# Starting increments for semaphores whose first loop wait was for zero, across the projection, key-maximum, update, expert and combine phases

A Trainium2 kernel in raw Bass, reviewed for correctness before it was run.

## The reference

~~~python
import numpy as np
import jax
import jax.numpy as jnp
def _softmax(x, axis=-1):
    return jax.nn.softmax(x, axis=axis)
def _gelu(x):
    return jax.nn.gelu(x, approximate=True)
def _silu(x):
    return jax.nn.silu(x)
def _sigmoid(x):
    return jax.nn.sigmoid(x)
def _layernorm(x, axis=-1, eps=1e-05):
    m = jnp.mean(x, axis=axis, keepdims=True)
    v = jnp.var(x, axis=axis, keepdims=True)
    return (x - m) / jnp.sqrt(v + eps)
def _scatter_add(tgt, idx, src, axis=0):
    return tgt.at[idx].add(src)
def _segment_sum(src, seg, n):
    return jax.ops.segment_sum(src, seg, n)
kernel_name = 'mk_gps_d1_gnn_r16_40a5b1'
def setup_inputs(seed: int=0):
    np.random.seed(seed)
    _w = jnp.asarray
    def _rec_inputs():
        import jax
        import jax.numpy as jnp
        _gk = jax.random.key(seed)
        x = -0.0003713 + 1 * jax.random.normal(jax.random.fold_in(_gk, 1), (6250, 256), jnp.float32)
        src = jax.random.randint(jax.random.fold_in(_gk, 2), (100000,), 0, 6250, jnp.int32)
        dst = jax.random.randint(jax.random.fold_in(_gk, 3), (100000,), 0, 6250, jnp.int32)
        _o = jnp.argsort(dst, stable=True)
        src = src[_o]
        dst = dst[_o]
        return (x, src, dst)
    x, src, dst = _rec_inputs()
    def _L0_gnn_setup():
        import jax, jax.numpy as jnp
        import numpy as np
        N_NODES = 3125
        N_EDGES = 50000
        IN_DIM = 256
        OUT_DIM = 32
        NUM_HEADS = 8
        key = jax.random.key(seed)
        ks = jax.random.split(key, 9)
        h = jax.random.normal(ks[0], (N_NODES, IN_DIM), dtype=jnp.float32)
        src = jax.random.randint(ks[1], (N_EDGES,), 0, N_NODES, dtype=jnp.int32)
        dst = jax.random.randint(ks[2], (N_EDGES,), 0, N_NODES, dtype=jnp.int32)
        s = 1.0 / np.sqrt(IN_DIM)
        W_lin = jax.random.uniform(ks[3], (IN_DIM, IN_DIM), jnp.float32, -s, s)
        b_lin = jax.random.uniform(ks[4], (IN_DIM,), jnp.float32, -s, s)
        W_gat = jax.random.normal(ks[5], (IN_DIM, NUM_HEADS * OUT_DIM), dtype=jnp.float32) * s
        attn_l = jax.random.normal(ks[6], (NUM_HEADS, OUT_DIM), dtype=jnp.float32) * 0.1
        attn_r = jax.random.normal(ks[7], (NUM_HEADS, OUT_DIM), dtype=jnp.float32) * 0.1
        gat_bias = jnp.zeros((NUM_HEADS * OUT_DIM,), dtype=jnp.float32)
        return {'h': h, 'src': src, 'dst': dst, 'W_lin': W_lin, 'b_lin': b_lin, 'W_gat': W_gat, 'attn_l': attn_l, 'attn_r': attn_r, 'gat_bias': gat_bias}
    _L0_gnn_all = _L0_gnn_setup()
    _L0_gnn_in = {k: v for k, v in _L0_gnn_all.items() if k in ('W_lin', 'b_lin', 'W_gat', 'attn_l', 'attn_r', 'gat_bias')}
    del _L0_gnn_all
    def _L0_mix_setup():
        import jax, jax.numpy as jnp
        import numpy as np
        BN_EPS = 1e-05
        key = jax.random.key(seed)
        ks = jax.random.split(key, 4)
        B, N, D = (8, 512, 256)
        outD = 256
        s = 1.0 / np.sqrt(D)
        return {'feature': jax.random.normal(ks[0], (B, N, D), dtype=jnp.float32), 'W_qk': jax.random.normal(ks[1], (2, D, D), dtype=jnp.float32) * s, 'b_qk': jnp.zeros((2, D), dtype=jnp.float32), 'W_v': jax.random.normal(ks[2], (D, outD), dtype=jnp.float32) * s, 'b_v': jnp.zeros((outD,), dtype=jnp.float32), 'gamma': jnp.ones((D,), dtype=jnp.float32), 'beta': jnp.zeros((D,), dtype=jnp.float32)}
    _L0_mix_all = _L0_mix_setup()
    _L0_mix_in = {k: v for k, v in _L0_mix_all.items() if k in ('W_qk', 'b_qk', 'W_v', 'b_v', 'gamma', 'beta')}
    del _L0_mix_all
    def _L0_ffn_setup():
        import jax, jax.numpy as jnp
        import numpy as np
        B, S, D, F, E, K = (8, 128, 256, 1024, 8, 2)
        key = jax.random.key(seed)
        ks = jax.random.split(key, 10)
        s = 0.02
        return {'x': jax.random.normal(ks[0], (B, S, D), dtype=jnp.float32), 'Wr': jax.random.normal(ks[1], (D, E), dtype=jnp.float32) * s, 'W1s': jax.random.normal(ks[2], (D, F), dtype=jnp.float32) * s, 'b1s': jnp.zeros((F,), dtype=jnp.float32), 'W2s': jax.random.normal(ks[3], (F, D), dtype=jnp.float32) * s, 'b2s': jnp.zeros((D,), dtype=jnp.float32), 'W1p': jax.random.normal(ks[4], (E, D, F), dtype=jnp.float32) * s, 'b1p': jnp.zeros((E, F), dtype=jnp.float32), 'W2p': jax.random.normal(ks[5], (E, F, D), dtype=jnp.float32) * s, 'b2p': jnp.zeros((E, D), dtype=jnp.float32)}
    _L0_ffn_all = _L0_ffn_setup()
    _L0_ffn_in = {k: v for k, v in _L0_ffn_all.items() if k in ('Wr', 'W1s', 'b1s', 'W2s', 'b2s', 'W1p', 'b1p', 'W2p', 'b2p')}
    del _L0_ffn_all
    return {'x': x, 'src': src, 'dst': dst, 'L0_gnn_W_lin': _L0_gnn_in['W_lin'], 'L0_gnn_b_lin': _L0_gnn_in['b_lin'], 'L0_gnn_W_gat': _L0_gnn_in['W_gat'], 'L0_gnn_attn_l': _L0_gnn_in['attn_l'], 'L0_gnn_attn_r': _L0_gnn_in['attn_r'], 'L0_gnn_gat_bias': _L0_gnn_in['gat_bias'], 'L0_mix_W_qk': _L0_mix_in['W_qk'], 'L0_mix_b_qk': _L0_mix_in['b_qk'], 'L0_mix_W_v': _L0_mix_in['W_v'], 'L0_mix_b_v': _L0_mix_in['b_v'], 'L0_mix_gamma': _L0_mix_in['gamma'], 'L0_mix_beta': _L0_mix_in['beta'], 'L0_ffn_Wr': _L0_ffn_in['Wr'], 'L0_ffn_W1s': _L0_ffn_in['W1s'], 'L0_ffn_b1s': _L0_ffn_in['b1s'], 'L0_ffn_W2s': _L0_ffn_in['W2s'], 'L0_ffn_b2s': _L0_ffn_in['b2s'], 'L0_ffn_W1p': _L0_ffn_in['W1p'], 'L0_ffn_b1p': _L0_ffn_in['b1p'], 'L0_ffn_W2p': _L0_ffn_in['W2p'], 'L0_ffn_b2p': _L0_ffn_in['b2p']}
def reference(x, src, dst, L0_gnn_W_lin, L0_gnn_b_lin, L0_gnn_W_gat, L0_gnn_attn_l, L0_gnn_attn_r, L0_gnn_gat_bias, L0_mix_W_qk, L0_mix_b_qk, L0_mix_W_v, L0_mix_b_v, L0_mix_gamma, L0_mix_beta, L0_ffn_Wr, L0_ffn_W1s, L0_ffn_b1s, L0_ffn_W2s, L0_ffn_b2s, L0_ffn_W1p, L0_ffn_b1p, L0_ffn_W2p, L0_ffn_b2p):
    import jax
    import jax.numpy as jnp
    def _L0_gnn_ref(h, src, dst, W_lin, b_lin, W_gat, attn_l, attn_r, gat_bias):
        import jax, jax.numpy as jnp
        import numpy as np
        N_NODES = 3125
        N_EDGES = 50000
        IN_DIM = 256
        OUT_DIM = 32
        NUM_HEADS = 8
        N = h.shape[0]
        h = h @ W_lin + b_lin
        h_in = h
        feat = (h @ W_gat).reshape(N, NUM_HEADS, OUT_DIM)
        el = jnp.sum(feat * attn_l, axis=-1)
        er = jnp.sum(feat * attn_r, axis=-1)
        e = jax.nn.leaky_relu(el[src] + er[dst], 0.2)
        m = jax.ops.segment_max(e, dst, num_segments=N)
        m = jnp.where(jnp.isfinite(m), m, 0.0)
        e = jnp.exp(e - m[dst])
        s = jax.ops.segment_sum(e, dst, num_segments=N)
        a = e / s[dst]
        msg = feat[src] * a[:, :, None]
        out = jax.ops.segment_sum(msg, dst, num_segments=N)
        out = out.reshape(N, NUM_HEADS * OUT_DIM) + gat_bias
        out = jax.nn.leaky_relu(out, 0.01)
        return h_in + out
    def _L0_mix_ref(feature, W_qk, b_qk, W_v, b_v, gamma, beta):
        import jax, jax.numpy as jnp
        import numpy as np
        BN_EPS = 1e-05
        QK = jnp.einsum('bnd,kde->bkne', feature, W_qk) + b_qk[None, :, None, :]
        value = jnp.einsum('bnd,de->bne', feature, W_v) + b_v
        query = QK[:, 0]
        key = QK[:, 1]
        sm = jax.nn.softmax(key, axis=1)
        lam = jnp.einsum('bnd,bne->bde', sm, value)
        mean = jnp.mean(lam, axis=(0, 2), keepdims=True)
        var = jnp.var(lam, axis=(0, 2), keepdims=True)
        bn = (lam - mean) * jax.lax.rsqrt(var + BN_EPS)
        bn = bn * gamma[None, :, None] + beta[None, :, None]
        return jnp.einsum('bnd,bde->bne', query, bn)
    def _L0_ffn_ref(x, Wr, W1s, b1s, W2s, b2s, W1p, b1p, W2p, b2p):
        import jax, jax.numpy as jnp
        import numpy as np
        B, S, D, F, E, K = (8, 128, 256, 1024, 8, 2)
        gelu = lambda t: jax.nn.gelu(t, approximate=False)
        shared = gelu(x @ W1s + b1s) @ W2s + b2s
        rw = jax.nn.softmax(x @ Wr, axis=-1)
        topw, topi = jax.lax.top_k(rw, K)
        topw = topw / jnp.sum(topw, axis=-1, keepdims=True)
        mask = jnp.sum(jax.nn.one_hot(topi, E, dtype=topw.dtype) * topw[..., None], axis=-2)
        h = gelu(jnp.einsum('bsd,edf->bsef', x, W1p) + b1p)
        priv = jnp.einsum('bsef,efd->bsed', h, W2p) + b2p
        routed = jnp.einsum('bsed,bse->bsd', priv, mask)
        return shared + routed
    xn = _layernorm(x, axis=-1)
    x = x + _L0_gnn_ref(xn, src, dst, L0_gnn_W_lin, L0_gnn_b_lin, L0_gnn_W_gat, L0_gnn_attn_l, L0_gnn_attn_r, L0_gnn_gat_bias) + _L0_mix_ref(xn[None], L0_mix_W_qk, L0_mix_b_qk, L0_mix_W_v, L0_mix_b_v, L0_mix_gamma, L0_mix_beta)[0]
    x = x + _L0_ffn_ref(_layernorm(x, axis=-1)[None], L0_ffn_Wr, L0_ffn_W1s, L0_ffn_b1s, L0_ffn_W2s, L0_ffn_b2s, L0_ffn_W1p, L0_ffn_b1p, L0_ffn_W2p, L0_ffn_b2p)[0]
    return x
_drawn_inputs = setup_inputs
def setup_inputs(seed=0):
    import zlib
    import numpy as np
    out = dict(_drawn_inputs(seed))
    spreads = {'L0_gnn_gat_bias': (0.0, 0.8),
     'L0_mix_b_qk': (0.0, 0.1),
     'L0_mix_b_v': (0.0, 0.1),
     'L0_mix_gamma': (1.0, 0.2),
     'L0_mix_beta': (0.0, 0.1),
     'L0_ffn_b1s': (0.0, 0.8),
     'L0_ffn_b2s': (0.0, 0.8),
     'L0_ffn_b1p': (0.0, 0.8),
     'L0_ffn_b2p': (0.0, 0.8)}
    factors = {'L0_gnn_b_lin': 8.0,
     'L0_gnn_W_gat': 8.0,
     'L0_gnn_attn_l': 8.0,
     'L0_gnn_attn_r': 8.0,
     'L0_ffn_Wr': 8.0,
     'L0_ffn_W1s': 8.0,
     'L0_ffn_W2s': 8.0,
     'L0_ffn_W1p': 8.0,
     'L0_ffn_W2p': 8.0}
    for name, (base, spread) in spreads.items():
        noise = np.random.default_rng([zlib.crc32(name.encode()), seed]).standard_normal(out[name].shape)
        drawn = base * np.exp(spread * noise) if base else spread * noise
        out[name] = jnp.asarray(drawn.astype(out[name].dtype))
    for name, factor in factors.items():
        out[name] = (out[name] * factor).astype(out[name].dtype)
    return out
~~~

## The kernel before

This version passed the check below.

Parts that the change does not touch are left out, as marked.

~~~python
from contextlib import ExitStack
import numpy as np
import concourse.bass as bass
from concourse import mybir
F32 = mybir.dt.float32
BF16 = mybir.dt.bfloat16
I32 = mybir.dt.int32
ALU = mybir.AluOpType
ACT = mybir.ActivationFunctionType
AX = mybir.AxisListType
ds = bass.ds
IndexOn = bass.IndirectOffsetOnAxis
P = 128
N, D = 6250, 256
E = 100000
H, HD = 8, 32
X, F = 8, 1024
DK = D // P
FK = F // P
NT = -(-N // P)
LAST = N - (NT - 1) * P
NP = NT * P
STRIP = -(-E // P)
ES = STRIP * P
EL_LAST = E - (P - 1) * STRIP
COLS = 17
STEPS = STRIP // COLS
assert STEPS * COLS == STRIP and STEPS % 2 == 0
GJ = 2
GE = GJ * P
NG = E // GE + NT
NG += -NG % 4
EROWS = E + GE + P * 2
GF = D + H
CH = 512
BLK = P
NRB = (2 * N) // BLK + X
NB = NT + NRB
NB += NB % 2
SLOTS = (NB - NT) * BLK
BIG = 1.0e30
EPS = 1.0e-5
PAD_DST = 8191
CREDIT = 2
def done(t):
    return t + 1 + CREDIT
def freed(t):
    return t + 1
def each_tile(eng):
    with eng.Fori(0, NT // 2) as i:
        for b in range(2):
            yield 2 * i + b, b, P, i
    yield NT - 1, 0, LAST, NT // 2
def settle(eng, sem):
    eng.sem_inc(sem, 1)
class Chain:
    def __init__(self, eng, sem, start=0):
        self.eng, self.sem, self.start, self.n = eng, sem, start, 0
    def __call__(self, ins):
        ins.then_inc(self.sem, 1)
        self.n += 1
        self.eng.wait_ge(self.sem, self.start + self.n)
class Kernel:
    def __init__(self, nc, ins, out):
        self.nc, self.ins, self.out = nc, ins, out
        self.stack = ExitStack()
        self.names = {}
        self.passed = self.stack.enter_context(nc.semaphore("waits_passed"))
        nc_ = nc
        d = lambda name, shape, dt=F32: nc_.dram_tensor(name, shape, dt).ap()
        self.feat_d = d("feat_rows", (N, D))
        self.el_d = d("el_rows", (N, H))
        self.scan_d = d("scan_rows", (ES, H))
        self.fill_d = d("fill_rows", (ES + NP, 2 * H))
        self.edge_d = d("edge_rows", (EROWS, H + 2))
        self.table_d = d("group_table", (2, 512), I32)
        self.x2_d = d("x2_rows", (NP, D))
        self.x2n_d = d("x2n_rows", (N, D))
        self.token_d = d("slot_tokens", (NB * BLK + 2 * NP, 1), I32)
        self.block_d = d("block_table", (1, 2 * P), I32)
        self.y_d = d("expert_rows", (NB * BLK, D))
    def sem(self, name):
        return self.stack.enter_context(self.nc.semaphore(name))
    def sb(self, stack, name, shape, dt=F32):
        return stack.enter_context(self.nc.sbuf_tensor(self.unique(name), shape, dt))
    def ps(self, stack, name, shape, dt=F32):
        return stack.enter_context(self.nc.psum_tensor(self.unique(name), shape, dt))
    def unique(self, name):
        self.names[name] = self.names.get(name, 0) + 1
        return name if self.names[name] == 1 else f"{name}_{self.names[name]}"
def prepare(k):
    nc, ins = k.nc, k.ins
    st = ExitStack()
    sb = lambda *a: k.sb(st, *a)
    w_gat = sb("w_gat", [P, DK, D])
    ext = sb("w_ext", [P, DK, D + 2 * H])
# ... lines 97 to 108 left out
    with nc.Block() as block:
        @block.sync
        def _(sp):
# ... lines 112 to 124 left out
            for a in range(0, w, 2048):
                m = min(2048, w - a)
                sp.dma_start(fr[:, a:a + m], zeros[:, 0:m]).then_inc(s_z, 16)
                n += 1
            tk = k.token_d[0:NB * BLK, :].rearrange("(p c) o -> p (c o)", p=P)
            sp.dma_start(tk, zeros[:, 0:NB].bitcast(I32)).then_inc(s_z, 16)
            sp.wait_ge(s_z, 1 + 16 * (n + 1))
        @block.gpsimd
        def _(pool):
# ... lines 134 to 140 left out
            link(pool.affine_select(out=k.upper[:, :], in_=k.upper[:, :], compare_op=ALU.is_gt, fill=0.0,
                                    base=0, pattern=[[1, P]], channel_multiplier=-1))
            link(pool.memset(k.ones[:, :], 1.0))
            link(pool.memset(k.eps[:, :], EPS))
            link(pool.iota(idx[:, :], [[1, P]], base=0, channel_multiplier=0))
# ... lines 146 to 185 left out
def project(k):
# ... lines 187 to 190 left out
    stats, mv, sd, rs = (sb(n, [P, 2, w]) for n, w in (("stats", 6), ("mv", 2), ("sd", 1), ("rs", 1)))
    xt = sb("xT_stage", [P, 2, DK, P])
    pt = [k.ps(st, f"pT{b}", [P, 512]) for b in range(2)]
    pf = [k.ps(st, f"pF{b}", [P, 512]) for b in range(2)]
    x_in = [k.sem(f"p1_x_in{b}") for b in range(2)]
    stored = [k.sem(f"p1_stored{b}") for b in range(2)]
    (mv_done, sd_done, xn_done, keep_done, tr_done, xt_done, xtk_done, feat_done, fs_done, er_done, own, z) = (
        k.sem("p1_" + n) for n in ("mv", "sd", "xn", "xn_kept", "transposed", "xT", "xT_kept", "feat", "fs",
                                   "er", "dve", "zero"))
    with nc.Block() as block:
        @block.sync
        def _(sp):
            for t, b, rows, i in each_tile(sp):
                sp.wait_ge(xn_done, freed(t))
                sp.dma_start(xs[:rows, b, :], ins["x"][ds(t * P, rows), :]).then_inc(x_in[b], 16)
        @block.gpsimd
        def _(pool):
            pool.sem_inc(keep_done, CREDIT)
            pool.memset(k.er[:, :, :], 0.0).then_inc(z, 1)
            for t, b, rows, i in each_tile(pool):
                pool.wait_ge(xn_done, done(t))
                pool.tensor_copy(k.xn[:rows, ds(t, 1), :], xn[:rows, b:b + 1, :]).then_inc(keep_done, 1)
                pool.wait_ge(fs_done, done(t))
                pool.dma_start(k.feat_d[ds(t * P, rows), :], fs[:rows, b, 0:D]).then_inc(stored[b], 16)
                pool.dma_start(k.el_d[ds(t * P, rows), :], fs[:rows, b, D:D + H]).then_inc(stored[b], 16)
            for b in range(2):
                pool.wait_ge(stored[b], 32 * (NT // 2 + 1 - b))
        @block.vector
        def _(dve):
            dve.sem_inc(xn_done, CREDIT)
            dve.sem_inc(fs_done, CREDIT)
            for t, b, rows, i in each_tile(dve):
                link = Chain(dve, own, 2 * t)
                dve.wait_ge(x_in[b], 16 * i + 16)
                link(dve.bn_stats(stats[:rows, b, :], xs[:rows, b, :]))
                settle(dve, k.passed)
                dve.bn_aggr(mv[:rows, b, :], stats[:rows, b, :]).then_inc(mv_done, 1)
                dve.wait_ge(sd_done, t + 1)
                link(dve.reciprocal(rs[:rows, b, :], sd[:rows, b, :]))
                dve.wait_ge(keep_done, freed(t))
                dve.wait_ge(tr_done, freed(t))
                dve.tensor_scalar(xn[:rows, b, :], xs[:rows, b, :], mv[:rows, b, 0:1], rs[:rows, b, :],
                                  ALU.subtract, ALU.mult).then_inc(xn_done, 1)
                dve.wait_ge(feat_done, done(t))
                dve.wait_ge(stored[b], 32 * i)
                dve.wait_ge(er_done, freed(t))
                dve.tensor_tensor(fs[:rows, b, :], pf[b][:rows, 0:D + 2 * H], k.b_feat[:rows, :],
                                  ALU.add).then_inc(fs_done, 1)
        @block.scalar
        def _(act):
            act.sem_inc(xt_done, CREDIT)
            act.sem_inc(xtk_done, CREDIT)
            act.sem_inc(er_done, CREDIT)
            act.wait_ge(z, 1)
            for t, b, rows, i in each_tile(act):
                act.wait_ge(mv_done, t + 1)
                nc.scalar.activation(sd[:rows, b, :], mv[:rows, b, 1:2], ACT.Sqrt,
                                     bias=k.eps[:rows, :]).then_inc(sd_done, 1)
                act.wait_ge(tr_done, done(t))
                act.wait_ge(feat_done, freed(t))
                src = pt[b][:, 0:DK * P].rearrange("p (k n) -> p k n", k=DK)[:, :, 0:rows]
                nc.scalar.activation(xt[:, b, :, 0:rows], src, ACT.Copy).then_inc(xt_done, 1)
                nc.scalar.activation(k.xnT[:, :, ds(t * P, rows)], src, ACT.Copy).then_inc(xtk_done, 1)
                act.wait_ge(fs_done, done(t))
# ... lines 255 to 274 left out
def collect(k):
# ... lines 276 to 286 left out
    NC = -(-N // CH)
    kmax = sb("key_max_chunks", [P, DK, NC])
    nb = sb("exp_bias", [P, 3, DK])
    es = sb("expT_stage", [P, 2, DK, P])
# ... lines 291 to 300 left out
    g_land = [k.sem(f"p2_gathered{b}") for b in range(2)]
    (ld, pad, z, kt_mm, key_done, kt_mx, nb_s, exp_done, et_done, e2_done, acc_done, oh_done, hist_mm, kept, own, own_p,
     own_a, tail_pe, tail_v, idx_done, sd_s) = (
        k.sem("p2_" + n) for n in ("loaded", "padded", "zeros", "keys", "keys_again", "keys_max", "bias", "exp",
                                   "exp_transposed", "exp_staged", "accumulated", "onehots", "histogram", "el_kept",
                                   "dve", "pool", "act", "tail_pe", "tail_dve", "index", "lam_sd"))
    def chunks(eng):
        with eng.Fori(0, NC - 1) as c:
            yield c, CH
        yield NC - 1, N - (NC - 1) * CH
    with nc.Block() as block:
        @block.sync
# ... lines 313 to 349 left out
                    keep(2 * i + b - 2, b, i)
                    gathers(2 * i + b, b)
            for b in range(2):
                keep(STEPS - 2 + b, b, STEPS // 2)
        @block.vector
        def _(dve):
            link = Chain(dve, own)
            link(dve.memset(dst_i[:, :], PAD_DST))
            dve.sem_inc(pad, 1)
            link(dve.memset(zf[:, :], 0.0))
            link(dve.memset(zb[:, :], 0.0))
            dve.sem_inc(z, 1)
            dve.wait_ge(ld, 16 * 11)
            link(dve.tensor_single_scalar(lo_i[:, :], dst_i[:, :], P - 1, ALU.bitwise_and))
            link(dve.tensor_copy(lo[:, :], lo_i[:, :]))
            link(dve.tensor_single_scalar(lo_i[:, :], dst_i[:, :], 7, ALU.logical_shift_right))
            link(dve.tensor_copy(hi[:, :], lo_i[:, :]))
            for c in range(DK):
                link(dve.tensor_copy(bq_rep[:, c, :], cols[:, 0, c:c + 1].broadcast_to([P, P])))
            for c, w in chunks(dve):
                dve.wait_ge(kt_mm, c + 1)
                for m in range(DK):
                    last = dve.reduce_max(kmax[:, m, ds(c, 1)], pk[m][:, 0:w], AX.X)
                last.then_inc(kt_mx, 1)
            dve.wait_ge(kt_mx, NC)
            for m in range(DK):
                link(dve.reduce_max(nb[:, 0, m:m + 1], kmax[:, m, :], AX.X))
            link(dve.tensor_tensor(nb[:, 1, :], nb[:, 0, :], cols[:, 1, :], ALU.add))
            dve.tensor_tensor(nb[:, 2, :], cols[:, 1, :], nb[:, 1, :], ALU.subtract).then_inc(nb_s, 1)
            dve.sem_inc(e2_done, CREDIT)
            for t, b, rows, i in each_tile(dve):
                dve.wait_ge(et_done, done(t))
                dve.wait_ge(acc_done, freed(t))
                dve.tensor_copy(e2[:rows, b, :], pe_[b][:rows, 0:D]).then_inc(e2_done, 1)
            dve.sem_inc(oh_done, CREDIT)
            with dve.Fori(0, STEPS // 2) as i:
                for b in range(2):
                    s = 2 * i + b
                    dve.wait_ge(hist_mm, freed(s))
                    dve.tensor_tensor(oh_lo[:, b, :, :], k.iota[:, :].unsqueeze(1).broadcast_to([P, COLS, P]),
                                      lo[:, ds(s * COLS, COLS)].unsqueeze(2).broadcast_to([P, COLS, P]), ALU.is_equal)
                    dve.tensor_tensor(oh_hi[:, b, :, :], k.iota[:, 0:NT].unsqueeze(1).broadcast_to([P, COLS, NT]),
                                      hi[:, ds(s * COLS, COLS)].unsqueeze(2).broadcast_to([P, COLS, NT]),
                                      ALU.is_equal).then_inc(oh_done, 1)
# ... lines 394 to 423 left out
        def _(act):
            act.sem_inc(exp_done, CREDIT)
            act.wait_ge(nb_s, 1)
            for t, b, rows, i in each_tile(act):
                act.wait_ge(key_done, done(t))
                act.wait_ge(et_done, freed(t))
                for m in range(DK):
                    last = nc.scalar.activation(es[:, b, m, 0:rows], pk[b][:, m * P:m * P + rows], ACT.Exp,
                                                bias=nb[:, 2, m:m + 1])
                last.then_inc(exp_done, 1)
            act.wait_ge(tail_v, 3)
            for m in range(DK):
                last = nc.scalar.activation(rg[:, m, 0:1], mv[:, m, 1:2], ACT.Sqrt, bias=k.eps[:, :])
            last.then_inc(sd_s, 1)
        @block.tensor
        def _(pe):
            pe.wait_ge(ld, 16 * 11)
            pe.wait_ge(z, 1)
            for c, w in chunks(pe):
                pe.wait_ge(kt_mx, c)
                for m in range(DK):
                    for q in range(DK):
                        last = nc.tensor.matmul(pk[m][:, 0:w], wk[:, q, m * P:(m + 1) * P],
                                                k.xnT[:, q, ds(c * CH, w)], start=q == 0, stop=q == DK - 1)
                last.then_inc(kt_mm, 1)
            pe.wait_ge(kt_mx, NC)
            pe.sem_inc(key_done, CREDIT)
            pe.sem_inc(et_done, CREDIT)
            pe.sem_inc(acc_done, CREDIT)
            for m in range(DK):
                nc.tensor.matmul(pp[m][:, 0:D + 1], zf[:, 0:P], zf[:, 0:D + 1], start=True, stop=False)
            nc.tensor.matmul(ph[:, 0:NT], zb[:, :], zb[:, 0:NT], start=True, stop=False)
            for t, b, rows, i in each_tile(pe):
                pe.wait_ge(exp_done, freed(t))
                for m in range(DK):
                    for q in range(DK):
                        last = nc.tensor.matmul(pk[b][:, m * P:m * P + rows], wk[:, q, m * P:(m + 1) * P],
                                                k.xnT[:, q, ds(t * P, rows)], start=q == 0, stop=q == DK - 1)
                last.then_inc(key_done, 1)
                pe.wait_ge(exp_done, done(t))
                pe.wait_ge(e2_done, freed(t))
                for m in range(DK):
                    last = nc.tensor.transpose(pe_[b][:rows, m * P:(m + 1) * P], es[:, b, m, 0:rows], k.ident[:, :])
                last.then_inc(et_done, 1)
                pe.wait_ge(e2_done, done(t))
                for m in range(DK):
                    nc.tensor.matmul(pp[m][:, 0:D], e2[:rows, b, m * P:(m + 1) * P], k.xn[:rows, ds(t, 1), :],
                                     start=False, stop=False)
                    last = nc.tensor.matmul(pp[m][:, D:D + 1], e2[:rows, b, m * P:(m + 1) * P], k.ones[:rows, 0:1],
                                            start=False, stop=False)
                last.then_inc(acc_done, 1)
# ... lines 475 to 506 left out
def scan_max(k):
# ... lines 508 to 531 left out
    with nc.Block() as block:
# ... lines 533 to 562 left out
        def _(dve):
# ... lines 564 to 571 left out
            link(dve.memset(gk[:, :], 0.0))
            link(dve.tensor_tensor_scan(base[:, 1:T1], k.ones[:, 0:NT], total[:, 0:NT], 0.0, ALU.mult, ALU.add))
            link(dve.tensor_tensor(start[:, :], pa[:, 0:NT], base[:, 0:NT], ALU.add))
            dve.wait_ge(cons, 2)
# ... lines 576 to 588 left out
            link(dve.tensor_copy(gkf[:, 0:NT], gi[:, 0:NT]))
            link(dve.tensor_tensor_scan(gk[:, 1:T1], k.ones[:, 0:NT], gkf[:, 0:NT], 0.0, ALU.mult, ALU.add))
            link(dve.scalar_tensor_tensor(val[:, :], gk[:, :], -float(GE), base[:, :], ALU.mult, ALU.add))
            b3 = lambda a, n: a.unsqueeze(1).broadcast_to([P, G4, n])
# ... lines 593 to 626 left out
        def _(pe):
            nc.tensor.matmul(pa[:, 0:NT], k.upper[:, :], k.count[:, :], start=True, stop=True)
            nc.tensor.matmul(pb[:, 0:NT], k.ones[:, :], k.count[:, :], start=True, stop=True).then_inc(pe_s, 1)
            pe.wait_ge(v_s, 5)
            nc.tensor.transpose(pc[0:H, 0:P], a8[:, :], k.ident[:, :])
# ... lines 632 to 635 left out
def scan_weights(k):
# ... lines 637 to 639 left out
    R = H + 2
# ... lines 641 to 707 left out
def message(k):
# ... lines 709 to 711 left out
    U, R = 4, H + 2
# ... lines 713 to 809 left out
def update(k):
# ... lines 811 to 818 left out
    pu = [k.ps(st, f"pU{b}", [P, 512]) for b in range(2)]
    pt = [k.ps(st, f"pT{b}", [P, 512]) for b in range(2)]
    pl = [k.ps(st, f"pL{b}", [P, 512]) for b in range(2)]
    x_in = [k.sem(f"p6_x_in{b}") for b in range(2)]
    stored = [k.sem(f"p6_stored{b}") for b in range(2)]
    (ld, xt_done, mm_done, u_done, mv_done, sd_done, xn_done, tr_done, x2t_done, lg_mm, lg_done, own, z) = (
        k.sem("p6_" + n) for n in ("loaded", "xT", "products", "x2", "mv", "sd", "x2n", "transposed", "x2T",
                                   "logits_mm", "logits", "dve", "zero"))
    LINKS = 9
    with nc.Block() as block:
        @block.sync
        def _(sp):
            sp.dma_start(gb[:, :], ins["L0_gnn_gat_bias"].partition_broadcast(P)).then_inc(ld, 16)
            sp.dma_start(wr[:, :, :], ins["L0_ffn_Wr"].rearrange("(k p) n -> p k n", p=P)).then_inc(ld, 16)
            for t, b, rows, i in each_tile(sp):
                sp.wait_ge(u_done, freed(t))
                sp.dma_start(xs[:rows, b, :], ins["x"][ds(t * P, rows), :]).then_inc(x_in[b], 16)
        @block.gpsimd
        def _(pool):
            for t, b, rows, i in each_tile(pool):
                pool.wait_ge(xn_done, done(t))
                pool.dma_start(k.x2_d[ds(t * P, rows), :], x2[:rows, b, :]).then_inc(stored[b], 16)
                pool.dma_start(k.x2n_d[ds(t * P, rows), :], xn[:rows, b, :]).then_inc(stored[b], 16)
            for b in range(2):
                pool.wait_ge(stored[b], 32 * (NT // 2 + 1 - b))
        @block.vector
        def _(dve):
            dve.memset(k.logits[:, :, :], 0.0).then_inc(z, 1)
            dve.sem_inc(u_done, CREDIT)
            dve.sem_inc(xn_done, CREDIT)
            dve.wait_ge(ld, 32)
            for t, b, rows, i in each_tile(dve):
                link = Chain(dve, own, LINKS * t)
                h3 = lambda a: a.rearrange("p (h c) -> p h c", h=H)
                link(dve.tensor_scalar(s1[:rows, :].unsqueeze(1), k.agg[:rows, ds(t, 1), D:GF], 1.0e-30, None, ALU.max))
                link(dve.reciprocal(s1[:rows, :], s1[:rows, :]))
                link(dve.tensor_tensor(h3(g1[:rows, :]), k.agg[:rows, ds(t, 1), 0:D].rearrange("p a (h c) -> p (a h) c", h=H),
                                       s1[:rows, :].unsqueeze(2).broadcast_to([rows, H, HD]), ALU.mult))
                link(dve.tensor_tensor(g1[:rows, :], g1[:rows, :], gb[:rows, :], ALU.add))
                dve.wait_ge(mm_done, done(t))
                link(dve.tensor_tensor(g2[:rows, :], pu[b][:rows, 0:D], k.cb[:rows, :], ALU.add))
                link(dve.scalar_tensor_tensor(g1[:rows, :], g1[:rows, :], 0.01, g1[:rows, :], ALU.mult, ALU.max))
                dve.wait_ge(x_in[b], 16 * i + 16)
                link(dve.tensor_tensor(g2[:rows, :], g2[:rows, :], xs[:rows, b, :], ALU.add))
                dve.wait_ge(stored[b], 32 * i)
                dve.tensor_tensor(x2[:rows, b, :], g1[:rows, :], g2[:rows, :], ALU.add).then_inc(u_done, 1)
                dve.wait_ge(u_done, done(t))
                link(dve.bn_stats(stats[:rows, b, :], x2[:rows, b, :]))
                settle(dve, k.passed)
                dve.bn_aggr(mv[:rows, b, :], stats[:rows, b, :]).then_inc(mv_done, 1)
                dve.wait_ge(sd_done, t + 1)
                link(dve.reciprocal(rs[:rows, b, :], sd[:rows, b, :]))
                dve.wait_ge(tr_done, freed(t))
                dve.tensor_scalar(xn[:rows, b, :], x2[:rows, b, :], mv[:rows, b, 0:1], rs[:rows, b, :],
                                  ALU.subtract, ALU.mult).then_inc(xn_done, 1)
                assert link.n == LINKS
        @block.scalar
        def _(act):
            act.sem_inc(xt_done, CREDIT)
            act.sem_inc(x2t_done, CREDIT)
            act.sem_inc(lg_done, CREDIT)
            act.wait_ge(z, 1)
            for t, b, rows, i in each_tile(act):
                act.wait_ge(mm_done, freed(t))
# ... lines 883 to 913 left out
def route(k):
# ... lines 915 to 932 left out
    with nc.Block() as block:
# ... lines 934 to 955 left out
        def _(dve):
# ... lines 957 to 987 left out
            for e in range(X):
                link(dve.tensor_tensor_scan(tb[:, 1:T1, e], k.ones[:, 0:NT], q3[:, :, e], 0.0, ALU.mult, ALU.add))
            link(dve.tensor_scalar(nbf[:, :], tb[:, NT, :], float(BLK - 1), None, ALU.add))
            link(dve.tensor_copy(nbi[:, :], nbf[:, :]))
            link(dve.tensor_single_scalar(nbi[:, :], nbi[:, :], BLK.bit_length() - 1, ALU.logical_shift_right))
            link(dve.tensor_copy(nbf[:, :], nbi[:, :]))
            link(dve.memset(be[:, 0:1], 0.0))
            link(dve.tensor_tensor_scan(be[:, 1:X + 1], k.ones[:, 0:X], nbf[:, :], 0.0, ALU.mult, ALU.add))
            link(dve.tensor_tensor(slot[:, :, :], pr[:, 0:NT * X].rearrange("p (t e) -> p t e", e=X), tb[:, 0:NT, :], ALU.add))
            link(dve.tensor_scalar(nbf[:, :], be[:, 0:X], float(BLK), float(NT * BLK), ALU.mult, ALU.add))
            link(dve.tensor_tensor(slot[:, :, :], slot[:, :, :], nbf[:, :].unsqueeze(1).broadcast_to([P, NT, X]), ALU.add))
            for j, oh in enumerate((oh1, oh2)):
# ... lines 1000 to 1002 left out
                link(dve.tensor_scalar(spare[:, :], valid[:, :], 1.0, -1.0, ALU.subtract, ALU.mult))
                link(dve.tensor_scalar(t8[:, :, 0], node[:, :], float(NB * BLK + j * NP), None, ALU.add))
                link(dve.tensor_tensor(spare[:, :], spare[:, :], t8[:, :, 0], ALU.mult))
                link(dve.tensor_tensor(sc[j][:, :], spare[:, :], pos[:, :], ALU.add))
# ... lines 1007 to 1015 left out
        def _(pe):
            pe.wait_ge(v_s, 2)
            s2 = sel[:, :, :].rearrange("p t e -> p (t e)")
            nc.tensor.matmul(pr[:, 0:NT * X], k.upper[:, :], s2, start=True, stop=True)
            nc.tensor.matmul(pq[:, 0:NT * X], k.ones[:, :], s2, start=True, stop=True).then_inc(pe_s, 1)
    st.close()
def experts(k):
# ... lines 1023 to 1025 left out
    XA = X + 1
    w1, w2 = sb("w_up", [P, XA, DK, F]), sb("w_down", [P, XA, FK, D])
    b1, b2 = sb("b_up", [P, XA, FK]), sb("b_down_rows", [P, XA, D])
    tabs = sb("block_row", [1, 2 * P], I32)
    idx, xg = sb("token_index", [P, 2, 1], I32), sb("tokens", [P, 2, D])
    xt, hp, ht, y = (sb(n, [P, 2, w]) for n, w in (("tokensT", DK * P), ("hidden", F), ("hiddenT", FK * P), ("result", D)))
    HF = F // 2
    px = k.ps(st, "pX", [P, 512])
# ... lines 1034 to 1036 left out
    idx_in, x_in, stored = ([k.sem(f"p8_{n}{b}") for b in range(2)] for n in ("index", "tokens", "stored"))
    tab_in, sh_in, all_in, tx, xt_s, up, hp_s, th, gl, dn, y_s = (k.sem("p8_" + n) for n in (
        "table", "shared_weights", "weights", "turned", "tokensT", "up", "hidden", "hidden_turned", "gelu", "down", "result"))
    FIRST = NT // 2
    assert 2 * FIRST <= NT - 1
    def steps(eng, head, body, tail, between=None):
        head()
        for a, z in ((0, FIRST), (FIRST, NB // 2 - 1)):
            with eng.Fori(a, z) as i:
                for b in range(2):
                    body(2 * i + b, b, i)
            if between and a == 0:
                between()
        body(NB - 2, 0, NB // 2 - 1)
        tail()
    def load_weights(q, names, sem, e0, e1):
        u1, c1, d1, c2 = names
        for e in range(e0, e1):
            pick = (lambda a: a) if e0 == X else (lambda a: a[e])
            q.dma_start(w1[:, e, :, :], pick(ins[u1]).rearrange("(c p) f -> p c f", p=P)).then_inc(sem, 16)
            q.dma_start(w2[:, e, :, :], pick(ins[d1]).rearrange("(c p) n -> p c n", p=P)).then_inc(sem, 16)
            with nc.allow_non_contiguous_dma("short bias columns"):
                q.dma_start(b1[:, e, :], pick(ins[c1]).rearrange("(c p) -> p c", p=P)).then_inc(sem, 16)
            q.dma_start(b2[:, e, :], pick(ins[c2]).partition_broadcast(P)).then_inc(sem, 16)
    with nc.Block() as block:
        @block.sync
        def _(sp):
            sp.dma_start(tabs[:, :], k.block_d).then_inc(tab_in, 16)
            for b in range(2):
                sp.dma_start(idx[:, b, :], k.token_d[b * BLK:(b + 1) * BLK, :]).then_inc(idx_in[b], 16)
            load_weights(sp, ("L0_ffn_W1s", "L0_ffn_b1s", "L0_ffn_W2s", "L0_ffn_b2s"), sh_in, X, XA)
            load_weights(sp, ("L0_ffn_W1p", "L0_ffn_b1p", "L0_ffn_W2p", "L0_ffn_b2p"), all_in, 0, X)
            def store(s, b, i):
                sp.wait_ge(y_s, done(s))
                sp.dma_start(k.y_d[ds(s * BLK, BLK), :], y[:, b, :]).then_inc(stored[b], 16)
            with sp.Fori(0, NB // 2 - 1) as i:
                for b in range(2):
                    s = 2 * i + b
                    sp.wait_ge(x_in[b], 16 * i + 16)
                    sp.dma_start(idx[:, b, :], k.token_d[ds((s + 2) * BLK, BLK), :]).then_inc(idx_in[b], 16)
                    store(s, b, i)
            for b in range(2):
                store(NB - 2 + b, b, NB // 2 - 1)
            for b in range(2):
                sp.wait_ge(stored[b], 16 * (NB // 2))
        @block.gpsimd
        def _(pool):
            with pool.Fori(0, NB // 2) as i:
                for b in range(2):
                    pool.wait_ge(idx_in[b], 16 * i + 16)
                    settle(pool, k.passed)
                    pool.wait_ge(tx, 2 * i + b + 1)
                    settle(pool, k.passed)
                    pool.indirect_dma_start(xg[:, b, :], None, k.x2n_d[:, :], IndexOn(ap=idx[:, b, :], axis=0)).then_inc(x_in[b], 16)
        @block.vector
        def _(dve):
            def turn(s, b):
                dve.wait_ge(tx, done(s))
                dve.tensor_copy(xt[:, b, :], px[:, 0:DK * P]).then_inc(xt_s, 1)
            def hidden(s, b):
                dve.wait_ge(th, 2 * freed(s))
                for j in range(2):
                    dve.wait_ge(up, 2 * s + j + 1)
                    dve.tensor_copy(hp[:, b, j * HF:(j + 1) * HF], ph[j][:, :]).then_inc(hp_s, 1)
            def result(s, b, i):
                e = dve.value_load(tabs[0:1, ds(s, 1)], min_val=0, max_val=X)
                dve.wait_ge(dn, done(s))
                dve.wait_ge(stored[b], 16 * i)
                dve.tensor_tensor(y[:, b:b + 1, :], py[b][:, 0:D].unsqueeze(1), b2[:, ds(e, 1), :], ALU.add).then_inc(y_s, 1)
            def head():
                dve.sem_inc(y_s, CREDIT)
                dve.wait_ge(sh_in, 64)
                dve.wait_ge(tab_in, 16)
                turn(0, 0)
                turn(1, 1)
                hidden(0, 0)
            def body(s, b, i):
                last = isinstance(s, int)
                if not last:
                    turn(s + 2, b)
                hidden(s + 1, 1 - b)
                result(s, b, i)
            steps(dve, head, body, lambda: result(NB - 1, 1, NB // 2 - 1), lambda: dve.wait_ge(all_in, 64 * X))
        @block.scalar
        def _(act):
            def gelu(s, b):
                e = act.value_load(tabs[0:1, ds(s, 1)], min_val=0, max_val=X)
                act.wait_ge(dn, freed(s))
                for c in range(FK):
                    if c % 4 == 0:
                        act.wait_ge(th, 2 * CREDIT + 2 * s + c // 4 + 1)
                    nc.scalar.activation(ht[:, b, c * P:(c + 1) * P], pg[c // 4][:, c % 4 * P:(c % 4 + 1) * P], ACT.Gelu,
                                         bias=b1[:, ds(e, 1), c]).then_inc(gl, 1)
            act.wait_ge(sh_in, 64)
            act.wait_ge(tab_in, 16)
            steps(act, lambda: None, lambda s, b, i: gelu(s, b), lambda: gelu(NB - 1, 1), lambda: act.wait_ge(all_in, 64 * X))
        @block.tensor
        def _(pe):
            def turn(s, b, i):
                pe.wait_ge(x_in[b], 16 * i + 16)
                pe.wait_ge(xt_s, s)
                for c in range(DK):
                    last = nc.tensor.transpose(px[:, c * P:(c + 1) * P], xg[:, b, c * P:(c + 1) * P], k.ident[:, :])
                last.then_inc(tx, 1)
            def first_layer(s, b, e, j):
                pe.wait_ge(xt_s, s + 1)
                pe.wait_ge(hp_s, 2 * s)
                for c in range(DK):
                    last = nc.tensor.matmul(ph[j][:, :], xt[:, b, c * P:(c + 1) * P],
                                            w1[:, ds(e, 1), c, j * HF:(j + 1) * HF], start=c == 0, stop=c == DK - 1)
                last.then_inc(up, 1)
            def turn_hidden(s, b):
                pe.wait_ge(hp_s, 2 * s + 2)
                pe.wait_ge(gl, FK * s)
                for c in range(FK):
                    last = nc.tensor.transpose(pg[c // 4][:, c % 4 * P:(c % 4 + 1) * P], hp[:, b, c * P:(c + 1) * P], k.ident[:, :])
                    if c % 4 == 3:
                        last.then_inc(th, 1)
            def second_layer(s, b, e):
                pe.wait_ge(y_s, freed(s))
                for c in range(FK):
                    pe.wait_ge(gl, FK * s + c + 1)
                    last = nc.tensor.matmul(py[b][:, 0:D], ht[:, b, c * P:(c + 1) * P], w2[:, ds(e, 1), c, :],
                                            start=c == 0, stop=c == FK - 1)
                last.then_inc(dn, 1)
            def expert(s):
                return pe.value_load(tabs[0:1, ds(s, 1)], min_val=0, max_val=X)
            def head():
                pe.sem_inc(tx, CREDIT)
                pe.sem_inc(dn, CREDIT)
                pe.sem_inc(th, 2 * CREDIT)
                pe.wait_ge(sh_in, 64)
                pe.wait_ge(tab_in, 16)
                turn(0, 0, 0)
                turn(1, 1, 0)
                e = expert(0)
                first_layer(0, 0, e, 0)
                first_layer(0, 0, e, 1)
            def body(s, b, i):
                e0, e1 = expert(s), expert(s + 1)
                if not isinstance(s, int):
# ... lines 1178 to 1182 left out
            def tail():
                turn_hidden(NB - 1, 1)
                second_layer(NB - 1, 1, expert(NB - 1))
            steps(pe, head, body, tail, lambda: pe.wait_ge(all_in, 64 * X))
    st.close()
def combine(k):
# ... lines 1189 to 1194 left out
    picked, o_done, own = k.sem("p9_picked"), k.sem("p9_out"), k.sem("p9_dve")
    with nc.Block() as block:
        @block.sync
        def _(sp):
            for t, b, rows, i in each_tile(sp):
                sp.wait_ge(o_done, freed(t))
                sp.dma_start(base[:rows, b, :], k.x2_d[ds(t * P, rows), :]).then_inc(r_in[b], 16)
                sp.dma_start(shared[:rows, b, :], k.y_d[ds(t * P, rows), :]).then_inc(r_in[b], 16)
        @block.gpsimd
        def _(pool):
            for t, b, rows, i in each_tile(pool):
                pool.wait_ge(o_done, freed(t))
                pool.tensor_copy(idx[:, b, :, :], k.slot[:, :, ds(t, 1)]).then_inc(picked, 1)
                pool.wait_ge(picked, t + 1)
                settle(pool, k.passed)
                for j, into in enumerate((one, two)):
                    pool.indirect_dma_start(into[:, b, :], None, k.y_d[:, :], IndexOn(ap=idx[:, b, j, :], axis=0)).then_inc(y_in[b], 16)
        @block.scalar
        def _(act):
            for t, b, rows, i in each_tile(act):
                act.wait_ge(o_done, done(t))
                act.dma_start(k.out[ds(t * P, rows), :], o[:rows, b, :]).then_inc(stored[b], 16)
            for b in range(2):
                act.wait_ge(stored[b], 16 * (NT // 2 + 1 - b))
        @block.vector
        def _(dve):
            dve.sem_inc(o_done, CREDIT)
            for t, b, rows, i in each_tile(dve):
                link = Chain(dve, own, 2 * t)
                dve.wait_ge(r_in[b], 32 * i + 32)
                dve.wait_ge(stored[b], 16 * i)
                link(dve.tensor_tensor(o[:rows, b, :], base[:rows, b, :], shared[:rows, b, :], ALU.add))
                dve.wait_ge(y_in[b], 32 * i + 32)
                link(dve.scalar_tensor_tensor(o[:rows, b, :], one[:rows, b, :], k.gate[:rows, 0, ds(t, 1)], o[:rows, b, :], ALU.mult, ALU.add))
                dve.scalar_tensor_tensor(o[:rows, b, :], two[:rows, b, :], k.gate[:rows, 1, ds(t, 1)], o[:rows, b, :],
                                         ALU.mult, ALU.add).then_inc(o_done, 1)
    st.close()
def build(nc, ins, out):
    k = Kernel(nc, ins, out)
    k.outer = outer = ExitStack()
    sb = lambda *a: k.sb(outer, *a)
    k.ident, k.upper, k.ones, k.iota = (sb(n, [P, P]) for n in ("ident", "upper", "ones", "iota_row"))
    k.eps = sb("eps", [P, 1])
    k.er = sb("er", [P, NT, H])
    k.cb = sb("update_bias", [P, D])
    k.w_lin = sb("w_lin", [P, DK, D])
    k.logits, k.gate = sb("router_logits", [P, NT, X]), sb("gates", [P, 2, NT])
    k.slot = sb("slots_of_token", [P, 2, NT], I32)
    wide, edges, nodes = ExitStack(), ExitStack(), ExitStack()
    k.w_feat, k.b_feat = k.sb(wide, "w_feat", [P, DK, D + 2 * H]), k.sb(wide, "b_feat", [P, D + 2 * H])
# ... lines 1245 to 1266 left out
_INS = ['x', 'src', 'dst', 'L0_gnn_W_lin', 'L0_gnn_b_lin', 'L0_gnn_W_gat', 'L0_gnn_attn_l', 'L0_gnn_attn_r',
# ... lines 1268 to 1270 left out
def kernel(**inputs):
# ... lines 1272 to 1277 left out
    for name in _INS:
        a = _np.ascontiguousarray(inputs[name])
        arrays[f"in_{name}"] = a
        ins[name] = nc.dram_tensor(f"in_{name}", a.shape, _mybir.dt.from_np(a.dtype), kind="ExternalInput").ap()
    out = nc.dram_tensor("out_0", (N, D), _mybir.dt.float32, kind="ExternalOutput").ap()
# ... lines 1283 to 1286 left out
~~~

## The change

Several loops wait for a buffer to be free with a threshold that is zero on the first trip, such as `32 * i`, `c` or `FK * s`. This version gives each of those semaphores a starting amount and raises every matching wait by the same amount, so that no loop wait asks for zero. Compute semaphores get a `sem_inc` from the engine that increments them later. DMA semaphores get small copies from `k.ones` into rows of a scrap DRAM tensor, issued by `prime` on the same queue as the later stores.

~~~diff
--- before.py
+++ after.py
@@ -52,8 +52,13 @@
             yield 2 * i + b, b, P, i
     yield NT - 1, 0, LAST, NT // 2
 def settle(eng, sem):
     eng.sem_inc(sem, 1)
+def prime(k, queue, sems, n=1):
+    for s in sems:
+        for _ in range(n):
+            queue.dma_start(k.scrap_d[k.scraps:k.scraps + 1, :], k.ones[0:1, 0:32]).then_inc(s, 16)
+            k.scraps += 1
 class Chain:
     def __init__(self, eng, sem, start=0):
         self.eng, self.sem, self.start, self.n = eng, sem, start, 0
     def __call__(self, ins):
@@ -73,8 +78,9 @@
         self.scan_d = d("scan_rows", (ES, H))
         self.fill_d = d("fill_rows", (ES + NP, 2 * H))
         self.edge_d = d("edge_rows", (EROWS, H + 2))
         self.table_d = d("group_table", (2, 512), I32)
+        self.scrap_d, self.scraps = d("scrap_rows", (32, 32)), 0
         self.x2_d = d("x2_rows", (NP, D))
         self.x2n_d = d("x2n_rows", (N, D))
         self.token_d = d("slot_tokens", (NB * BLK + 2 * NP, 1), I32)
         self.block_d = d("block_table", (1, 2 * P), I32)
@@ -206,16 +212,17 @@
         @block.gpsimd
         def _(pool):
             pool.sem_inc(keep_done, CREDIT)
             pool.memset(k.er[:, :, :], 0.0).then_inc(z, 1)
+            prime(k, pool, stored, 2)
             for t, b, rows, i in each_tile(pool):
                 pool.wait_ge(xn_done, done(t))
                 pool.tensor_copy(k.xn[:rows, ds(t, 1), :], xn[:rows, b:b + 1, :]).then_inc(keep_done, 1)
                 pool.wait_ge(fs_done, done(t))
                 pool.dma_start(k.feat_d[ds(t * P, rows), :], fs[:rows, b, 0:D]).then_inc(stored[b], 16)
                 pool.dma_start(k.el_d[ds(t * P, rows), :], fs[:rows, b, D:D + H]).then_inc(stored[b], 16)
             for b in range(2):
-                pool.wait_ge(stored[b], 32 * (NT // 2 + 1 - b))
+                pool.wait_ge(stored[b], 32 * (NT // 2 + 2 - b))
         @block.vector
         def _(dve):
             dve.sem_inc(xn_done, CREDIT)
             dve.sem_inc(fs_done, CREDIT)
@@ -231,9 +238,9 @@
                 dve.wait_ge(tr_done, freed(t))
                 dve.tensor_scalar(xn[:rows, b, :], xs[:rows, b, :], mv[:rows, b, 0:1], rs[:rows, b, :],
                                   ALU.subtract, ALU.mult).then_inc(xn_done, 1)
                 dve.wait_ge(feat_done, done(t))
-                dve.wait_ge(stored[b], 32 * i)
+                dve.wait_ge(stored[b], 32 * i + 32)
                 dve.wait_ge(er_done, freed(t))
                 dve.tensor_tensor(fs[:rows, b, :], pf[b][:rows, 0:D + 2 * H], k.b_feat[:rows, :],
                                   ALU.add).then_inc(fs_done, 1)
         @block.scalar
@@ -365,14 +372,15 @@
             link(dve.tensor_single_scalar(lo_i[:, :], dst_i[:, :], 7, ALU.logical_shift_right))
             link(dve.tensor_copy(hi[:, :], lo_i[:, :]))
             for c in range(DK):
                 link(dve.tensor_copy(bq_rep[:, c, :], cols[:, 0, c:c + 1].broadcast_to([P, P])))
+            dve.sem_inc(kt_mx, 1)
             for c, w in chunks(dve):
                 dve.wait_ge(kt_mm, c + 1)
                 for m in range(DK):
                     last = dve.reduce_max(kmax[:, m, ds(c, 1)], pk[m][:, 0:w], AX.X)
                 last.then_inc(kt_mx, 1)
-            dve.wait_ge(kt_mx, NC)
+            dve.wait_ge(kt_mx, NC + 1)
             for m in range(DK):
                 link(dve.reduce_max(nb[:, 0, m:m + 1], kmax[:, m, :], AX.X))
             link(dve.tensor_tensor(nb[:, 1, :], nb[:, 0, :], cols[:, 1, :], ALU.add))
             dve.tensor_tensor(nb[:, 2, :], cols[:, 1, :], nb[:, 1, :], ALU.subtract).then_inc(nb_s, 1)
@@ -439,15 +447,15 @@
         def _(pe):
             pe.wait_ge(ld, 16 * 11)
             pe.wait_ge(z, 1)
             for c, w in chunks(pe):
-                pe.wait_ge(kt_mx, c)
+                pe.wait_ge(kt_mx, c + 1)
                 for m in range(DK):
                     for q in range(DK):
                         last = nc.tensor.matmul(pk[m][:, 0:w], wk[:, q, m * P:(m + 1) * P],
                                                 k.xnT[:, q, ds(c * CH, w)], start=q == 0, stop=q == DK - 1)
                 last.then_inc(kt_mm, 1)
-            pe.wait_ge(kt_mx, NC)
+            pe.wait_ge(kt_mx, NC + 1)
             pe.sem_inc(key_done, CREDIT)
             pe.sem_inc(et_done, CREDIT)
             pe.sem_inc(acc_done, CREDIT)
             for m in range(DK):
@@ -834,14 +842,15 @@
                 sp.wait_ge(u_done, freed(t))
                 sp.dma_start(xs[:rows, b, :], ins["x"][ds(t * P, rows), :]).then_inc(x_in[b], 16)
         @block.gpsimd
         def _(pool):
+            prime(k, pool, stored, 2)
             for t, b, rows, i in each_tile(pool):
                 pool.wait_ge(xn_done, done(t))
                 pool.dma_start(k.x2_d[ds(t * P, rows), :], x2[:rows, b, :]).then_inc(stored[b], 16)
                 pool.dma_start(k.x2n_d[ds(t * P, rows), :], xn[:rows, b, :]).then_inc(stored[b], 16)
             for b in range(2):
-                pool.wait_ge(stored[b], 32 * (NT // 2 + 1 - b))
+                pool.wait_ge(stored[b], 32 * (NT // 2 + 2 - b))
         @block.vector
         def _(dve):
             dve.memset(k.logits[:, :, :], 0.0).then_inc(z, 1)
             dve.sem_inc(u_done, CREDIT)
@@ -859,9 +868,9 @@
                 link(dve.tensor_tensor(g2[:rows, :], pu[b][:rows, 0:D], k.cb[:rows, :], ALU.add))
                 link(dve.scalar_tensor_tensor(g1[:rows, :], g1[:rows, :], 0.01, g1[:rows, :], ALU.mult, ALU.max))
                 dve.wait_ge(x_in[b], 16 * i + 16)
                 link(dve.tensor_tensor(g2[:rows, :], g2[:rows, :], xs[:rows, b, :], ALU.add))
-                dve.wait_ge(stored[b], 32 * i)
+                dve.wait_ge(stored[b], 32 * i + 32)
                 dve.tensor_tensor(x2[:rows, b, :], g1[:rows, :], g2[:rows, :], ALU.add).then_inc(u_done, 1)
                 dve.wait_ge(u_done, done(t))
                 link(dve.bn_stats(stats[:rows, b, :], x2[:rows, b, :]))
                 settle(dve, k.passed)
@@ -1061,8 +1070,9 @@
     with nc.Block() as block:
         @block.sync
         def _(sp):
             sp.dma_start(tabs[:, :], k.block_d).then_inc(tab_in, 16)
+            prime(k, sp, stored)
             for b in range(2):
                 sp.dma_start(idx[:, b, :], k.token_d[b * BLK:(b + 1) * BLK, :]).then_inc(idx_in[b], 16)
             load_weights(sp, ("L0_ffn_W1s", "L0_ffn_b1s", "L0_ffn_W2s", "L0_ffn_b2s"), sh_in, X, XA)
             load_weights(sp, ("L0_ffn_W1p", "L0_ffn_b1p", "L0_ffn_W2p", "L0_ffn_b2p"), all_in, 0, X)
@@ -1077,9 +1087,9 @@
                     store(s, b, i)
             for b in range(2):
                 store(NB - 2 + b, b, NB // 2 - 1)
             for b in range(2):
-                sp.wait_ge(stored[b], 16 * (NB // 2))
+                sp.wait_ge(stored[b], 16 * (NB // 2 + 1))
         @block.gpsimd
         def _(pool):
             with pool.Fori(0, NB // 2) as i:
                 for b in range(2):
@@ -1100,9 +1110,9 @@
                     dve.tensor_copy(hp[:, b, j * HF:(j + 1) * HF], ph[j][:, :]).then_inc(hp_s, 1)
             def result(s, b, i):
                 e = dve.value_load(tabs[0:1, ds(s, 1)], min_val=0, max_val=X)
                 dve.wait_ge(dn, done(s))
-                dve.wait_ge(stored[b], 16 * i)
+                dve.wait_ge(stored[b], 16 * i + 16)
                 dve.tensor_tensor(y[:, b:b + 1, :], py[b][:, 0:D].unsqueeze(1), b2[:, ds(e, 1), :], ALU.add).then_inc(y_s, 1)
             def head():
                 dve.sem_inc(y_s, CREDIT)
                 dve.wait_ge(sh_in, 64)
@@ -1126,8 +1136,9 @@
                     if c % 4 == 0:
                         act.wait_ge(th, 2 * CREDIT + 2 * s + c // 4 + 1)
                     nc.scalar.activation(ht[:, b, c * P:(c + 1) * P], pg[c // 4][:, c % 4 * P:(c % 4 + 1) * P], ACT.Gelu,
                                          bias=b1[:, ds(e, 1), c]).then_inc(gl, 1)
+            act.sem_inc(gl, FK)
             act.wait_ge(sh_in, 64)
             act.wait_ge(tab_in, 16)
             steps(act, lambda: None, lambda s, b, i: gelu(s, b), lambda: gelu(NB - 1, 1), lambda: act.wait_ge(all_in, 64 * X))
         @block.tensor
@@ -1146,17 +1157,17 @@
                                             w1[:, ds(e, 1), c, j * HF:(j + 1) * HF], start=c == 0, stop=c == DK - 1)
                 last.then_inc(up, 1)
             def turn_hidden(s, b):
                 pe.wait_ge(hp_s, 2 * s + 2)
-                pe.wait_ge(gl, FK * s)
+                pe.wait_ge(gl, FK * s + FK)
                 for c in range(FK):
                     last = nc.tensor.transpose(pg[c // 4][:, c % 4 * P:(c % 4 + 1) * P], hp[:, b, c * P:(c + 1) * P], k.ident[:, :])
                     if c % 4 == 3:
                         last.then_inc(th, 1)
             def second_layer(s, b, e):
                 pe.wait_ge(y_s, freed(s))
                 for c in range(FK):
-                    pe.wait_ge(gl, FK * s + c + 1)
+                    pe.wait_ge(gl, FK * s + FK + c + 1)
                     last = nc.tensor.matmul(py[b][:, 0:D], ht[:, b, c * P:(c + 1) * P], w2[:, ds(e, 1), c, :],
                                             start=c == 0, stop=c == FK - 1)
                 last.then_inc(dn, 1)
             def expert(s):
@@ -1210,20 +1221,21 @@
                 for j, into in enumerate((one, two)):
                     pool.indirect_dma_start(into[:, b, :], None, k.y_d[:, :], IndexOn(ap=idx[:, b, j, :], axis=0)).then_inc(y_in[b], 16)
         @block.scalar
         def _(act):
+            prime(k, act, stored)
             for t, b, rows, i in each_tile(act):
                 act.wait_ge(o_done, done(t))
                 act.dma_start(k.out[ds(t * P, rows), :], o[:rows, b, :]).then_inc(stored[b], 16)
             for b in range(2):
-                act.wait_ge(stored[b], 16 * (NT // 2 + 1 - b))
+                act.wait_ge(stored[b], 16 * (NT // 2 + 2 - b))
         @block.vector
         def _(dve):
             dve.sem_inc(o_done, CREDIT)
             for t, b, rows, i in each_tile(dve):
                 link = Chain(dve, own, 2 * t)
                 dve.wait_ge(r_in[b], 32 * i + 32)
-                dve.wait_ge(stored[b], 16 * i)
+                dve.wait_ge(stored[b], 16 * i + 16)
                 link(dve.tensor_tensor(o[:rows, b, :], base[:rows, b, :], shared[:rows, b, :], ALU.add))
                 dve.wait_ge(y_in[b], 32 * i + 32)
                 link(dve.scalar_tensor_tensor(o[:rows, b, :], one[:rows, b, :], k.gate[:rows, 0, ds(t, 1)], o[:rows, b, :], ALU.mult, ALU.add))
                 dve.scalar_tensor_tensor(o[:rows, b, :], two[:rows, b, :], k.gate[:rows, 1, ds(t, 1)], o[:rows, b, :],
~~~

## The check

The check is the build for the chip, then a run in the instruction-level simulator with its race detector on. The run must end, and the outputs must be finite and agree with the reference within bounds. The ways it can end:

A. it passes
B. a data race: two accesses to the same memory (SBUF, PSUM or DRAM) that nothing orders, a PSUM bank conflict among them
C. a semaphore race: a wait that different increments can meet, or an increment or clear that is not ordered with a wait and can change what the wait sees
D. deadlock or hang: instructions wait on each other for ever, whether the build finds the cycle, the simulator stops, or the run times out
E. NaN or inf turns up in an output or on the way
F. wrong values: finite, but they differ from the reference by more than the check allows
G. a read of memory that was never written or still holds another tile's data, or an access out of bounds
H. the build refuses the kernel: no space, an operand or instruction that the hardware rules do not allow, or a check of the builder such as low-precision accumulation
I. the chip stops the program with an error

## The review, before the run

**Constants.** NT = 49, so buffer 0 carries 25 tiles and buffer 1 carries 24. NC = 13. NRB = 97 + 8 = 105, NB = 154 and FK = 8.

**`stored` in `project` and `update`.**
- `prime(k, pool, stored, 2)` adds 32 to each semaphore, and each tile adds 32 through two stores.
- VectorE waits with `dve.wait_ge(stored[b], 32 * i + 32)`. For i = 0 only the two priming copies can meet it, because the tile's stores need `fs_done` (or `xn_done`), which VectorE raises after this wait.
- For i = 1 the threshold is 64, which is the primes plus both stores of the buffer's previous tile. Again the next stores cannot have been issued.
- The Trainium skill's page "DMA: Bandwidth & Descriptors" warns that two DMAs in flight on one semaphore can fill each other's counts. Here every threshold equals the sum of everything issued so far, so no partial sum can pass it.
- The closing wait `32 * (NT // 2 + 2 - b)` is 832 for b = 0 (32 + 25·32) and 800 for b = 1 (32 + 24·32). Both are exact.

**`stored` in `experts`.**
- SyncE primes 16 per buffer, and there are NB // 2 = 77 stores per buffer.
- VectorE waits for `16 * i + 16`. The store of the same trip waits for `y_s`, raised after that wait. On the last trip i = 76 asks for 1232 = 16 + 76·16.
- The closing `16 * (NB // 2 + 1)` is 1248 = 16 + 77·16.

**`stored` in `combine`.**
- ScalarE primes 16 per buffer. The last tile has i = 24 and asks for 400 = 16 + 24·16.
- The closing waits are 416 and 400, against 1 + 25 and 1 + 24 DMAs. Both are exact.

**`kt_mx`.**
- VectorE adds 1 before the chunk loop, and TensorE waits for `c + 1`. The count reaches c + 1 only after the maxima of chunk c − 1, so `pk` is not overwritten early.
- Both later waits became `NC + 1` = 14, which is one plus 13 increments.
- TensorE's first matmul now also waits for VectorE to pass `ld` and its short chain. The lines shown before the `sem_inc` wait for nothing from TensorE, so no cycle appears.

**`gl`.**
- `act.sem_inc(gl, FK)` is ScalarE's first instruction. `turn_hidden` asks for `FK * s + FK`, which is 8 for s = 0 and otherwise means every gelu of step s − 1.
- `second_layer` asks for `FK * s + FK + c + 1`, the old threshold plus 8.
- The first activation waits for `th`, which TensorE raises after passing its wait for 8. The starting amount and the real increments therefore cannot be confused.

**Scrap rows.**
- The tensor has 32 rows. The build uses 4 + 4 + 2 + 2 = 12, and `k.scraps += 1` gives each copy its own row, so no two writes overlap. Nothing reads the rows.
- Each phase ends with a full count on `stored`, which covers the priming copies.
- Source and destination are both [1, 32] float32 and contiguous.

**`k.ones`.** It is written by `pool.memset(k.ones[:, :], 1.0)` in the earlier `prepare` block and allocated on `outer`, so it should be alive in all four phases. No line shown writes it again, so the DMA reads are initialised and unopposed.

**One source per semaphore.** Pool, SyncE and ScalarE each prime the `stored` that the same queue later uses. `kt_mx` and `gl` are likewise started by the engine that increments them.

**Remaining zero waits.** `xt_s` and `hp_s` are asked for zero only in the static `head`, with unchanged values.

**Build and numerics.** The loop expressions have forms already in use, such as `16 * i + 16`. No SBUF, PSUM or semaphore is added, and the arithmetic is untouched.

**Least trusted place.** A wait on `kt_mx`, `gl` or `stored` in the omitted lines that kept its old threshold would pass one step early. Every user of these semaphores that the visible structure requires was raised. Second is how the detector treats the priming DMAs on `stored`, but paired stores on one semaphore already passed.

Chances: A 92%, B 2%, C 2.5%, D 1%, E 0.3%, F 0.5%, G 0.5%, H 1%, I 0.2%.

Forecast: A.

## The result

The version passed the check.

## Which parts matter

Each of these was run through the same check:

- the change without its part at lines 217 to 374 (from `pool.wait_ge(stored[b], 32 * (NT // 2 + 1 - b))`) of the kernel before: failed with a semaphore race ("SemaphoreRace: DVE (I-299) waits for semaphore $111 p1_stored0 >= 32, which can be met by Pool (I-191) (incremented it to 16), Pool (I-192) (incremented it to 32) and also by Pool (I-219) (incremented it to 48), Pool (I-224) (incremented it to 64): on hardware the wait may pass after either.")
- the change without its part at lines 843 to 1081 (from `pool.wait_ge(stored[b], 32 * (NT // 2 + 1 - b))`) of the kernel before: failed with a semaphore race ("SemaphoreRace: DVE (I-2462) waits for semaphore $183 p6_stored0 >= 32, which can be met by Pool (I-2354) (incremented it to 16), Pool (I-2355) (incremented it to 32) and also by Pool (I-2374) (incremented it to 48), Pool (I-2375) (incremented it to 64): on hardware the wait may pass after either.")
- the change without its part at lines 1158 to 1225 (from `pe.wait_ge(gl, FK * s + c + 1)`) of the kernel before: failed with a data race ("RaceCondition: Single-core race (core 0) / WRITE(hiddenT) without proper synchronization with prior op READ(hiddenT) which is PE instruction #2761, but this WRITE is only synchronized with PE instructions through #2754. / Prior Instruction I-4216 :  PE Matmult out=[dt.float32@pY0_set:[[512, 128], [1, 256]]] in=[dt.float32@w_down_set:R[PE_tmp_4214][[18432, 128], [1, 256]], dt.float32@hiddenT_set:[[2048, 128], [1, 128]]] start_tensor_calc=True stop_tensor_calc=False tile_size=(128, 128) tile_position=(0, 0) ")

## Why

The version holds because each raised wait equals the starting amount plus all earlier increments that the guarded buffer needs. For `kt_mx`, and for `stored` in `experts` and `combine`, no omission run's first failure tests the raised waits.

**`stored` in `project` and `update`.**
- Two priming copies bring each semaphore to 32. VectorE then waits at `dve.wait_ge(stored[b], 32 * i + 32)`.
- On trip 0 only the primes can meet 32. The same trip's stores wait for `fs_done` or `xn_done`, which VectorE raises after this wait.
- So the first wait also puts the primes before the first real stores. Later thresholds are exact sums: 64 is the primes plus the two stores of the buffer's previous tile.
- Two runs left the raised waits out and kept the primes. With `32 * i`, trip 0 asks for zero, and the first stores can be in flight beside the primes.
- The threshold 32 is then the one for i = 1. Both runs failed on it, naming two prime increments (16, 32) and two later ones (48, 64): "on hardware the wait may pass after either".
- A pass on the primes alone would let VectorE overwrite `fs` or `x2` while the previous tile's stores still read it.

**`gl` in `experts`.**
- ScalarE starts with `act.sem_inc(gl, FK)`, so `second_layer` must ask for `FK * s + FK + c + 1`.
- The third omission run kept the starting 8 and the raised wait in `turn_hidden`, but left `FK * s + c + 1`. At s = 0 the thresholds 1 to 8 are all met by the start alone, before any gelu. At later steps they are met one step early.
- That run reported a `hiddenT` write not ordered after a matmul's read. The matmul writes `pY0` with `start_tensor_calc=True`, so it is the c = 0 product of buffer 0.
- ScalarE's write waits for two things from TensorE: `dn`, which for step s covers the products up to step s − 2, and `th`, which comes from the same step's transposes. Neither orders it after the same step's products. That is consistent with "only synchronized with PE instructions through #2754". Which trip it was is not shown.

**`kt_mx` in `collect`.**
- VectorE runs `dve.sem_inc(kt_mx, 1)` before its chunk loop, and TensorE waits for `c + 1`. NC = 13 increments give 14, which both closing waits ask for as `NC + 1`.
- Dropping the starting 1 alone would hang. TensorE stands at `pe.wait_ge(kt_mx, c + 1)` ahead of the matmuls that raise `kt_mm`. VectorE stands at `dve.wait_ge(kt_mm, c + 1)` ahead of the `reduce_max` that raises `kt_mx`. Without the starting 1, each waits for the other.
- This was not run alone. The first omission run also dropped this increment, but its first reported failure was in `project`.

**`stored` in `experts` and `combine`.**
- One prime of 16 per buffer goes with `16 * i + 16`. The closing sums are 1248 (16 + 77·16) in `experts`, and 416 and 400 in `combine`.
- The second and third omission runs also dropped parts of this, but their first reported failures lay in `update` and `experts`. Separate omission: not run.

**Scrap copies.** `k.scraps += 1` gives each of the 12 copies its own row of 32, and `k.ones` is filled in `prepare`. Two copies of one phase sharing a row would be unordered writes to the same bytes (not run).

**What is not settled.** The kernel before passed with its zero waits, so no run shows that the starting amounts were needed. The runs show only that a starting amount and the waits on the same semaphore must move together. Each omission run dropped several edits at once, and only the first failure of each is known.

## On a chip

No run on a chip is shown. The Trainium skill's DMA page says HWDGE may raise a completion semaphore part-way before any data lands, and that DMAs sharing one semaphore can fill each other's counts. By the code each raised `stored` wait asks for the full sum of everything issued so far, so it should hold there too, but that rests on the page and on counting, not on a measurement.

## The review in hindsight

The forecast was right, and the step that decided it was the first bullet list. It noted that on trip 0 only the primes can meet 32 "because the tile's stores need `fs_done` (or `xn_done`), which VectorE raises after this wait". It then checked that every later threshold "equals the sum of everything issued so far". The two semaphore-race omission runs break exactly this: with `32 * i`, trip 0 waits for nothing and 32 can be met by the primes or by the stores.

The `gl` step was also right: "the old threshold plus 8" is the edit whose omission gave the data race on `hiddenT`.

The least-trusted remark, that a user of `kt_mx`, `gl` or `stored` "that kept its old threshold would pass one step early", describes what the omission runs produced. No such user shows in the printed lines of the passing version. The review found no cycle at `kt_mx`, but did not say that dropping the starting 1 would hang, though the two waits quoted under Why show it.

## What to carry to other kernels

When a semaphore is given a starting amount, raise every wait on it by the same amount, in every engine; one wait left behind can pass on the starting amount alone. When the starting amount comes from DMAs, a wait for the full starting amount before the first real DMA on that semaphore keeps the two groups apart; if they are in flight together, a threshold below their total can be met by either. Check each threshold on a DMA semaphore as the exact sum of everything that can have been issued on it by then, leaving out what is issued only after a wait for the DMAs it counts.
